# Moving the duplicated layer activations from SBUF to PSUM, sharing the layer accumulator banks with the MLP, and deferring the layer-1 ReLUs into the next step on ScalarE

A Trainium2 kernel in raw Bass, reviewed for correctness before it was run.

## The reference

~~~python
import numpy as np
import jax
import jax.numpy as jnp
def _softmax(x, axis=-1):
    return jax.nn.softmax(x, axis=axis)
def _gelu(x):
    return jax.nn.gelu(x, approximate=True)
def _silu(x):
    return jax.nn.silu(x)
def _sigmoid(x):
    return jax.nn.sigmoid(x)
def _layernorm(x, axis=-1, eps=1e-05):
    m = jnp.mean(x, axis=axis, keepdims=True)
    v = jnp.var(x, axis=axis, keepdims=True)
    return (x - m) / jnp.sqrt(v + eps)
def _scatter_add(tgt, idx, src, axis=0):
    return tgt.at[idx].add(src)
def _segment_sum(src, seg, n):
    return jax.ops.segment_sum(src, seg, n)
kernel_name = 'mk_dlrm_tower_d1_rec_r8_1eb9c9'
def setup_inputs(seed: int=0):
    np.random.seed(seed)
    _w = jnp.asarray
    def _rec_inputs():
        import jax
        import jax.numpy as jnp
        _tk = jax.random.key(seed)
        dense_ctx = jax.random.normal(jax.random.fold_in(_tk, 190), (1024, 16), jnp.float32)
        ids = jnp.stack([jax.random.randint(jax.random.fold_in(_tk, 200 + f), (1024,), 0, v, jnp.int32) for f, v in enumerate([125000, 1000, 1000, 125000, 1000, 125000, 12500, 1250, 1250, 125000, 1000, 1000, 12500, 12500, 12500, 1000, 1250, 125000, 1000, 1000, 125000, 1000, 125000, 1000, 125000, 125000, 12500, 1000, 1000, 125000, 1000, 12500, 1250, 12500, 125000, 12500, 12500, 125000, 125000])], axis=1)
        tbl_0 = 0.05 * jax.random.normal(jax.random.fold_in(_tk, 500 + 0), (125000, 16), jnp.float32)
        tbl_1 = 0.05 * jax.random.normal(jax.random.fold_in(_tk, 500 + 1), (1000, 16), jnp.float32)
        tbl_2 = 0.05 * jax.random.normal(jax.random.fold_in(_tk, 500 + 2), (1000, 16), jnp.float32)
        tbl_3 = 0.05 * jax.random.normal(jax.random.fold_in(_tk, 500 + 3), (125000, 16), jnp.float32)
        tbl_4 = 0.05 * jax.random.normal(jax.random.fold_in(_tk, 500 + 4), (1000, 16), jnp.float32)
        tbl_5 = 0.05 * jax.random.normal(jax.random.fold_in(_tk, 500 + 5), (125000, 16), jnp.float32)
        tbl_6 = 0.05 * jax.random.normal(jax.random.fold_in(_tk, 500 + 6), (12500, 16), jnp.float32)
        tbl_7 = 0.05 * jax.random.normal(jax.random.fold_in(_tk, 500 + 7), (1250, 16), jnp.float32)
        tbl_8 = 0.05 * jax.random.normal(jax.random.fold_in(_tk, 500 + 8), (1250, 16), jnp.float32)
        tbl_9 = 0.05 * jax.random.normal(jax.random.fold_in(_tk, 500 + 9), (125000, 16), jnp.float32)
        tbl_10 = 0.05 * jax.random.normal(jax.random.fold_in(_tk, 500 + 10), (1000, 16), jnp.float32)
        tbl_11 = 0.05 * jax.random.normal(jax.random.fold_in(_tk, 500 + 11), (1000, 16), jnp.float32)
        tbl_12 = 0.05 * jax.random.normal(jax.random.fold_in(_tk, 500 + 12), (12500, 16), jnp.float32)
        tbl_13 = 0.05 * jax.random.normal(jax.random.fold_in(_tk, 500 + 13), (12500, 16), jnp.float32)
        tbl_14 = 0.05 * jax.random.normal(jax.random.fold_in(_tk, 500 + 14), (12500, 16), jnp.float32)
        tbl_15 = 0.05 * jax.random.normal(jax.random.fold_in(_tk, 500 + 15), (1000, 16), jnp.float32)
        tbl_16 = 0.05 * jax.random.normal(jax.random.fold_in(_tk, 500 + 16), (1250, 16), jnp.float32)
        tbl_17 = 0.05 * jax.random.normal(jax.random.fold_in(_tk, 500 + 17), (125000, 16), jnp.float32)
        tbl_18 = 0.05 * jax.random.normal(jax.random.fold_in(_tk, 500 + 18), (1000, 16), jnp.float32)
        tbl_19 = 0.05 * jax.random.normal(jax.random.fold_in(_tk, 500 + 19), (1000, 16), jnp.float32)
        tbl_20 = 0.05 * jax.random.normal(jax.random.fold_in(_tk, 500 + 20), (125000, 16), jnp.float32)
        tbl_21 = 0.05 * jax.random.normal(jax.random.fold_in(_tk, 500 + 21), (1000, 16), jnp.float32)
        tbl_22 = 0.05 * jax.random.normal(jax.random.fold_in(_tk, 500 + 22), (125000, 16), jnp.float32)
        tbl_23 = 0.05 * jax.random.normal(jax.random.fold_in(_tk, 500 + 23), (1000, 16), jnp.float32)
        tbl_24 = 0.05 * jax.random.normal(jax.random.fold_in(_tk, 500 + 24), (125000, 16), jnp.float32)
        tbl_25 = 0.05 * jax.random.normal(jax.random.fold_in(_tk, 500 + 25), (125000, 16), jnp.float32)
        tbl_26 = 0.05 * jax.random.normal(jax.random.fold_in(_tk, 500 + 26), (12500, 16), jnp.float32)
        tbl_27 = 0.05 * jax.random.normal(jax.random.fold_in(_tk, 500 + 27), (1000, 16), jnp.float32)
        tbl_28 = 0.05 * jax.random.normal(jax.random.fold_in(_tk, 500 + 28), (1000, 16), jnp.float32)
        tbl_29 = 0.05 * jax.random.normal(jax.random.fold_in(_tk, 500 + 29), (125000, 16), jnp.float32)
        tbl_30 = 0.05 * jax.random.normal(jax.random.fold_in(_tk, 500 + 30), (1000, 16), jnp.float32)
        tbl_31 = 0.05 * jax.random.normal(jax.random.fold_in(_tk, 500 + 31), (12500, 16), jnp.float32)
        tbl_32 = 0.05 * jax.random.normal(jax.random.fold_in(_tk, 500 + 32), (1250, 16), jnp.float32)
        tbl_33 = 0.05 * jax.random.normal(jax.random.fold_in(_tk, 500 + 33), (12500, 16), jnp.float32)
        tbl_34 = 0.05 * jax.random.normal(jax.random.fold_in(_tk, 500 + 34), (125000, 16), jnp.float32)
        tbl_35 = 0.05 * jax.random.normal(jax.random.fold_in(_tk, 500 + 35), (12500, 16), jnp.float32)
        tbl_36 = 0.05 * jax.random.normal(jax.random.fold_in(_tk, 500 + 36), (12500, 16), jnp.float32)
        tbl_37 = 0.05 * jax.random.normal(jax.random.fold_in(_tk, 500 + 37), (125000, 16), jnp.float32)
        tbl_38 = 0.05 * jax.random.normal(jax.random.fold_in(_tk, 500 + 38), (125000, 16), jnp.float32)
        _rk = jax.random.fold_in(_tk, 7)
        W_top1 = 0.0606339 * jax.random.normal(jax.random.fold_in(_tk, 801), (272, 512), jnp.float32)
        W_top2 = 0.0441942 * jax.random.normal(jax.random.fold_in(_tk, 802), (512, 256), jnp.float32)
        W_top3 = 0.0625 * jax.random.normal(jax.random.fold_in(_tk, 803), (256, 1), jnp.float32)
        b_top1 = jnp.zeros((512,), jnp.float32)
        b_top2 = jnp.zeros((256,), jnp.float32)
        return (dense_ctx, ids, tbl_0, tbl_1, tbl_2, tbl_3, tbl_4, tbl_5, tbl_6, tbl_7, tbl_8, tbl_9, tbl_10, tbl_11, tbl_12, tbl_13, tbl_14, tbl_15, tbl_16, tbl_17, tbl_18, tbl_19, tbl_20, tbl_21, tbl_22, tbl_23, tbl_24, tbl_25, tbl_26, tbl_27, tbl_28, tbl_29, tbl_30, tbl_31, tbl_32, tbl_33, tbl_34, tbl_35, tbl_36, tbl_37, tbl_38, W_top1, b_top1, W_top2, b_top2, W_top3)
    dense_ctx, ids, tbl_0, tbl_1, tbl_2, tbl_3, tbl_4, tbl_5, tbl_6, tbl_7, tbl_8, tbl_9, tbl_10, tbl_11, tbl_12, tbl_13, tbl_14, tbl_15, tbl_16, tbl_17, tbl_18, tbl_19, tbl_20, tbl_21, tbl_22, tbl_23, tbl_24, tbl_25, tbl_26, tbl_27, tbl_28, tbl_29, tbl_30, tbl_31, tbl_32, tbl_33, tbl_34, tbl_35, tbl_36, tbl_37, tbl_38, W_top1, b_top1, W_top2, b_top2, W_top3 = _rec_inputs()
    def _L0_rec_setup():
        import jax, jax.numpy as jnp
        import numpy as np
        B, F0, D = (256, 39, 16)
        LAYER_SIZES = [128, 128, 128]
        key = jax.random.key(seed)
        ks = jax.random.split(key, 1 + 2 * len(LAYER_SIZES))
        inputs = jax.random.normal(ks[0], (B, F0, D), dtype=jnp.float32)
        out = {'inputs': inputs}
        field_nums = [F0]
        for i, size in enumerate(LAYER_SIZES):
            fk = field_nums[-1]
            fan_in = F0 * fk
            scale = np.sqrt(2.0 / (fan_in + size)).astype(np.float32)
            out[f'w{i}'] = jax.random.normal(ks[1 + 2 * i], (F0, fk, size), dtype=jnp.float32) * scale
            out[f'b{i}'] = jnp.zeros((size,), dtype=jnp.float32)
            field_nums.append(size // 2)
        return out
    _L0_rec_all = _L0_rec_setup()
    _L0_rec_in = {k: v for k, v in _L0_rec_all.items() if k in ('w0', 'w1', 'w2', 'b0', 'b1', 'b2')}
    del _L0_rec_all
    return {'dense_ctx': dense_ctx, 'ids': ids, 'tbl_0': tbl_0, 'tbl_1': tbl_1, 'tbl_2': tbl_2, 'tbl_3': tbl_3, 'tbl_4': tbl_4, 'tbl_5': tbl_5, 'tbl_6': tbl_6, 'tbl_7': tbl_7, 'tbl_8': tbl_8, 'tbl_9': tbl_9, 'tbl_10': tbl_10, 'tbl_11': tbl_11, 'tbl_12': tbl_12, 'tbl_13': tbl_13, 'tbl_14': tbl_14, 'tbl_15': tbl_15, 'tbl_16': tbl_16, 'tbl_17': tbl_17, 'tbl_18': tbl_18, 'tbl_19': tbl_19, 'tbl_20': tbl_20, 'tbl_21': tbl_21, 'tbl_22': tbl_22, 'tbl_23': tbl_23, 'tbl_24': tbl_24, 'tbl_25': tbl_25, 'tbl_26': tbl_26, 'tbl_27': tbl_27, 'tbl_28': tbl_28, 'tbl_29': tbl_29, 'tbl_30': tbl_30, 'tbl_31': tbl_31, 'tbl_32': tbl_32, 'tbl_33': tbl_33, 'tbl_34': tbl_34, 'tbl_35': tbl_35, 'tbl_36': tbl_36, 'tbl_37': tbl_37, 'tbl_38': tbl_38, 'W_top1': W_top1, 'b_top1': b_top1, 'W_top2': W_top2, 'b_top2': b_top2, 'W_top3': W_top3, 'L0_rec_w0': _L0_rec_in['w0'], 'L0_rec_w1': _L0_rec_in['w1'], 'L0_rec_w2': _L0_rec_in['w2'], 'L0_rec_b0': _L0_rec_in['b0'], 'L0_rec_b1': _L0_rec_in['b1'], 'L0_rec_b2': _L0_rec_in['b2']}
def reference(dense_ctx, ids, tbl_0, tbl_1, tbl_2, tbl_3, tbl_4, tbl_5, tbl_6, tbl_7, tbl_8, tbl_9, tbl_10, tbl_11, tbl_12, tbl_13, tbl_14, tbl_15, tbl_16, tbl_17, tbl_18, tbl_19, tbl_20, tbl_21, tbl_22, tbl_23, tbl_24, tbl_25, tbl_26, tbl_27, tbl_28, tbl_29, tbl_30, tbl_31, tbl_32, tbl_33, tbl_34, tbl_35, tbl_36, tbl_37, tbl_38, W_top1, b_top1, W_top2, b_top2, W_top3, L0_rec_w0, L0_rec_w1, L0_rec_w2, L0_rec_b0, L0_rec_b1, L0_rec_b2):
    import jax
    import jax.numpy as jnp
    def _L0_rec_ref(inputs, w0, w1, w2, b0, b1, b2):
        import jax, jax.numpy as jnp
        import numpy as np
        B, F0, D = (256, 39, 16)
        LAYER_SIZES = [128, 128, 128]
        x0 = inputs
        xk = inputs
        params = [(w0, b0), (w1, b1), (w2, b2)]
        n_layers = len(params)
        direct = []
        for idx, (W, b) in enumerate(params):
            z = jnp.einsum('bhd,bkd,hks->bsd', x0, xk, W) + b[None, :, None]
            z = jax.nn.relu(z)
            if idx != n_layers - 1:
                half = z.shape[1] // 2
                xk = z[:, :half, :]
                direct.append(z[:, half:, :])
            else:
                direct.append(z)
        logit = jnp.sum(jnp.concatenate(direct, axis=1), axis=-1)
        return logit
    e = jnp.stack([tbl_0[ids[:, 0]], tbl_1[ids[:, 1]], tbl_2[ids[:, 2]], tbl_3[ids[:, 3]], tbl_4[ids[:, 4]], tbl_5[ids[:, 5]], tbl_6[ids[:, 6]], tbl_7[ids[:, 7]], tbl_8[ids[:, 8]], tbl_9[ids[:, 9]], tbl_10[ids[:, 10]], tbl_11[ids[:, 11]], tbl_12[ids[:, 12]], tbl_13[ids[:, 13]], tbl_14[ids[:, 14]], tbl_15[ids[:, 15]], tbl_16[ids[:, 16]], tbl_17[ids[:, 17]], tbl_18[ids[:, 18]], tbl_19[ids[:, 19]], tbl_20[ids[:, 20]], tbl_21[ids[:, 21]], tbl_22[ids[:, 22]], tbl_23[ids[:, 23]], tbl_24[ids[:, 24]], tbl_25[ids[:, 25]], tbl_26[ids[:, 26]], tbl_27[ids[:, 27]], tbl_28[ids[:, 28]], tbl_29[ids[:, 29]], tbl_30[ids[:, 30]], tbl_31[ids[:, 31]], tbl_32[ids[:, 32]], tbl_33[ids[:, 33]], tbl_34[ids[:, 34]], tbl_35[ids[:, 35]], tbl_36[ids[:, 36]], tbl_37[ids[:, 37]], tbl_38[ids[:, 38]]], axis=1)
    z = _L0_rec_ref(e, L0_rec_w0, L0_rec_w1, L0_rec_w2, L0_rec_b0, L0_rec_b1, L0_rec_b2)
    z = z.reshape(z.shape[0], -1)
    h = jnp.concatenate([z, dense_ctx], axis=1)
    h = jnp.maximum(h @ W_top1 + b_top1, 0.0)
    h = jnp.maximum(h @ W_top2 + b_top2, 0.0)
    y = h @ W_top3
    return y
_drawn_inputs = setup_inputs
def setup_inputs(seed=0):
    import zlib
    import numpy as np
    out = dict(_drawn_inputs(seed))
    spreads = {'b_top1': (0.0, 2.0),
     'b_top2': (0.0, 2.0),
     'L0_rec_b0': (0.0, 0.353),
     'L0_rec_b1': (0.0, 0.532),
     'L0_rec_b2': (0.0, 0.8)}
    factors = {'tbl_0': 8.0,
     'tbl_1': 8.0,
     'tbl_2': 8.0,
     'tbl_3': 8.0,
     'tbl_4': 8.0,
     'tbl_5': 8.0,
     'tbl_6': 8.0,
     'tbl_7': 8.0,
     'tbl_8': 8.0,
     'tbl_9': 8.0,
     'tbl_10': 8.0,
     'tbl_11': 8.0,
     'tbl_12': 8.0,
     'tbl_13': 8.0,
     'tbl_14': 8.0,
     'tbl_15': 8.0,
     'tbl_16': 8.0,
     'tbl_17': 8.0,
     'tbl_18': 8.0,
     'tbl_19': 8.0,
     'tbl_20': 8.0,
     'tbl_21': 8.0,
     'tbl_22': 8.0,
     'tbl_23': 8.0,
     'tbl_24': 8.0,
     'tbl_25': 8.0,
     'tbl_26': 8.0,
     'tbl_27': 8.0,
     'tbl_28': 8.0,
     'tbl_29': 8.0,
     'tbl_30': 8.0,
     'tbl_31': 8.0,
     'tbl_32': 8.0,
     'tbl_33': 8.0,
     'tbl_34': 8.0,
     'tbl_35': 8.0,
     'tbl_36': 8.0,
     'tbl_37': 8.0,
     'tbl_38': 8.0,
     'L0_rec_w0': 8.0,
     'L0_rec_w1': 6.25,
     'L0_rec_w2': 4.829,
     'dense_ctx': 8.0}
    for name, (base, spread) in spreads.items():
        noise = np.random.default_rng([zlib.crc32(name.encode()), seed]).standard_normal(out[name].shape)
        drawn = base * np.exp(spread * noise) if base else spread * noise
        out[name] = jnp.asarray(drawn.astype(out[name].dtype))
    for name, factor in factors.items():
        out[name] = (out[name] * factor).astype(out[name].dtype)
    return out
~~~

## The kernel before

This version passed the check below.

~~~python
import concourse.bass as bass
from concourse import mybir
FP32 = mybir.dt.float32
FP32R = mybir.dt.float32r
I32 = mybir.dt.int32
ALU = mybir.AluOpType
ACT = mybir.ActivationFunctionType
AX = mybir.AxisListType
B, F, D, S = 1024, 39, 16, 128
HALF = S // 2
CHUNK = 128
CHUNKS = B // CHUNK
QS = 4
SB = CHUNK // QS
N = SB * D
STEPS = CHUNKS * QS
SHIFTS = (F + 1) // 2
SLOTS = S // F
ROWS0 = SLOTS * F
TILES0 = -(-SHIFTS // SLOTS)
LAST0 = (SHIFTS - SLOTS * (TILES0 - 1)) * F
TILES = (F + 1) // 2
LASTT = (F - 2 * (TILES - 1)) * HALF
GT = 4
GROUPS = {0: [(0, 4), (4, TILES0)], 1: [(a, a + GT) for a in range(0, TILES, GT)]}
GROUPS[2] = GROUPS[1]
SPLIT = {0: (0, 1), 1: (0, 1, 2), 2: (2,)}
G_FIRST = len(GROUPS[0]) + len(GROUPS[1])
G_STEP = G_FIRST + len(GROUPS[2])
K_FIRST = len(SPLIT[0]) + len(SPLIT[1])
K_STEP = K_FIRST + len(SPLIT[2])
RING = 4
HRING = 2
J1, J2, DENSE = 512, 256, 16
MN = 512
def rows_of(layer, tile):
    if layer == 0:
        return LAST0 if tile == TILES0 - 1 else ROWS0
    return LASTT if tile == TILES - 1 else S
def tile_at(layer, t, split):
    at = 0
    for l in range(3):
        for g, (a, b) in enumerate(GROUPS[l]):
            if (g in SPLIT[l]) == split:
                if l == layer and a <= t < b:
                    return at + t - a
                at += b - a
    return at
def build(nc, dense, ids, tables, wa, wb, w1, w2, biases, wt1, bt1, wt2, bt2, wt3, ident, out):
    def sb(name, shape, dt=FP32):
        return nc.alloc_sbuf_tensor(name, shape, dt)
    sem = nc.alloc_semaphore
    x0_dram = nc.dram_tensor("x0_scratch", [STEPS, 2 * F, N], FP32).ap()
    ids_all = sb("ids_all", [CHUNK, CHUNKS, F], I32)
    ids_now = sb("ids_now", [CHUNK, F], I32)
    emb = sb("emb", [CHUNK, F * D])
    x0t = sb("x0t", [F, QS, D, SB])
    eye = sb("eye", [128, 128])
    x0_rep = sb("x0_rep", [ROWS0, N])
    x0_shift = sb("x0_shift", [ROWS0, TILES0, N])
    x0_pair = sb("x0_pair", [S, 2, TILES, N])
    x_dup = {1: sb("x1_dup", [S, N]), 2: sb("x2_dup", [S, N])}
    direct01 = sb("direct01", [S, N])
    direct2 = sb("direct2", [S, N])
    logit01 = sb("logit01", [S, B])
    logit2 = sb("logit2", [S, B])
    prod_ptr = nc.sbuf_base
    prod = sb("prod", [S, RING, GT, N])
    low = nc.alloc_sbuf_tensor_at("low", [S, RING, GT, N], FP32R, offset=prod_ptr)
    high = sb("high", [S, HRING, GT, N], FP32R)
    n32, nsp = tile_at(3, 0, False), tile_at(3, 0, True)
    w_32 = sb("w_32", [S, n32, S])
    w_hi = sb("w_hi", [S, nsp, S], FP32R)
    w_lo = sb("w_lo", [S, nsp, S], FP32R)
    bias = sb("bias", [S, 3])
    bias_t1 = sb("bias_t1", [128, J1 // 128])
    bias_t2 = sb("bias_t2", [128, J2 // 128])
    w_t3 = sb("w_t3", [128, J2 // 128])
    stage = prod[:, :, :, :].rearrange("p r g n -> p (r g n)").rearrange("p (t s) -> p t s", s=S)
    STAGE = {0: 0, 1: 2 * TILES0, 2: 2 * TILES0 + TILES}
    even = x0_pair[:, 0, :, :].rearrange("p t n -> p (t n)")
    odd = x0_pair[:, 1, :, :].rearrange("p t n -> p (t n)")
    w_t1 = even[:, 0:3 * J1].rearrange("p (k j) -> p k j", k=3)
    w_t2 = even[:, 3 * J1:3 * J1 + 4 * J2].rearrange("p (k j) -> p k j", k=4)
    dense_t = even[0:DENSE, 3 * J1 + 4 * J2:3 * J1 + 4 * J2 + B]
    y_row = even[0:1, 3 * J1 + 4 * J2 + B:3 * J1 + 4 * J2 + 2 * B]
    dense_in = even[:, 3 * J1 + 4 * J2 + 2 * B:3 * J1 + 4 * J2 + 2 * B + CHUNKS * DENSE].rearrange(
        "p (c f) -> p c f", f=DENSE)
    h1 = odd[:, 0:4 * B].rearrange("p (m b) -> p m b", m=4)
    h2 = odd[:, 4 * B:6 * B].rearrange("p (m b) -> p m b", m=2)
    z_ps = {l: nc.alloc_psum_tensor(f"z{l}_ps", [S, N], FP32) for l in range(3)}
    tr_ps = [nc.alloc_psum_tensor(f"tr{i}_ps", [S, N], FP32) for i in range(2)]
    MR = 3
    mlp_ps = [nc.alloc_psum_tensor(f"mlp{i}_ps", [128, MN], FP32) for i in range(MR)]
    s_ids, s_idsc, s_eye, s_dense = sem("ids_loaded"), sem("ids_copied"), sem("eye_loaded"), sem("dense_loaded")
    s_w, s_bias, s_wz = sem("weights_loaded"), sem("biases_loaded"), sem("weights_zeroed")
    s_xz = sem("x0_pads_zeroed")
    s_ws, s_wp = sem("weights_summed"), sem("weights_ready")
    s_emb = sem("emb_gathered")
    s_tr, s_trc, s_scr = sem("transposed"), sem("transposes_copied"), sem("x0_stored")
    s_shift, s_pair = sem("shifts_loaded"), [sem("pairs_loaded_even"), sem("pairs_loaded_odd")]
    s_prod, s_used = sem("products_ready"), sem("products_used")
    s_hi, s_lo = sem("high_ready"), sem("low_ready")
    s_z = {l: sem(f"z{l}_ready") for l in range(3)}
    s_x = {1: sem("x1_ready"), 2: sem("x2_ready")}
    s_d = {l: sem(f"direct{l}_ready") for l in range(3)}
    s_sum01, s_sum2 = sem("direct01_summed"), sem("direct2_summed")
    s_wt = sem("mlp_weights_loaded")
    s_dtr, s_dtc = sem("dense_transposed"), sem("dense_copied")
    s_m, s_mr = sem("mlp_product_ready"), sem("mlp_relu_done")
    s_out = sem("y_stored")
    s_pe_note, s_pool_note = sem("transposes_begun"), sem("gathers_begun")
    def layers_of(c, q):
        if c is None:
            return (0, 1)
        return (2,) if q == QS - 1 and isinstance(c, int) and c == CHUNKS - 1 else (0, 2, 1)
    def start_of(c, q, layer):
        g, k = (0, 0) if c is None else (G_FIRST + G_STEP * q + G_STEP * QS * c, K_FIRST + K_STEP * q + K_STEP * QS * c)
        for l in layers_of(c, q):
            if l == layer:
                return g, k
            g, k = g + len(GROUPS[l]), k + len(SPLIT[l])
    def step_of(c, q, layer):
        return 0 if c is None else QS * c + (q + (0 if layer == 2 else 1))
    def slot_of(c, q, layer):
        last = isinstance(c, int) and c == CHUNKS - 1 and layers_of(c, q) == (2,)
        if c is None or last:
            return start_of(c, q, layer)
        return start_of(0, q, layer)
    block = nc.Block()
    with block:
        @block.sync
        def _(sp):
            sp.dma_start(ids_all[:, :, :], ids.rearrange("(c p) f -> p c f", p=CHUNK)).then_inc(s_ids, 16)
            sp.dma_start(eye[:, :], ident).then_inc(s_eye, 16)
            sp.wait_ge(s_wz, 1)
            full = ROWS0 * (TILES0 - 1)
            sp.dma_start(stage[0:ROWS0, 0:TILES0 - 1, :],
                         wa[0:full, :].rearrange("(t p) s -> p t s", p=ROWS0)).then_inc(s_w, 16)
            sp.dma_start(stage[0:LAST0, TILES0 - 1, :], wa[full:full + LAST0, :]).then_inc(s_w, 16)
            sp.dma_start(stage[F:ROWS0, TILES0, :], wb[F:ROWS0, :]).then_inc(s_w, 16)
            sp.dma_start(stage[0:ROWS0, TILES0 + 1:2 * TILES0 - 1, :],
                         wb[ROWS0:full, :].rearrange("(t p) s -> p t s", p=ROWS0)).then_inc(s_w, 16)
            sp.dma_start(stage[0:LAST0, 2 * TILES0 - 1, :], wb[full:full + LAST0, :]).then_inc(s_w, 16)
            for l, w in ((1, w1), (2, w2)):
                flat = w.rearrange("h k s -> (h k) s")
                n = S * (TILES - 1)
                sp.dma_start(stage[:, STAGE[l]:STAGE[l] + TILES - 1, :],
                             flat[0:n, :].rearrange("(t p) s -> p t s", p=S)).then_inc(s_w, 16)
                sp.dma_start(stage[0:LASTT, STAGE[l] + TILES - 1, :], flat[n:n + LASTT, :]).then_inc(s_w, 16)
            def row(i, r):
                return x0_dram[i, r, :]
            def load_shifts(i):
                for j in range(SLOTS):
                    tiles = len(range(j, SHIFTS, SLOTS))
                    at = row(i, j)
                    sp.dma_start(x0_shift[j * F:(j + 1) * F, 0:tiles, :],
                                 bass.AP(at.tensor, at.offset, [[N, F], [SLOTS * N, tiles], [1, N]])).then_inc(s_shift, 16)
                    sp.dma_start(x0_rep[j * F:(j + 1) * F, :], x0_dram[i, 0:F, :]).then_inc(s_shift, 16)
            def load_pairs(i, parity):
                for j in range(2):
                    tiles = len(range(j, F, 2))
                    at = row(i, j)
                    sp.dma_start(x0_pair[j * HALF:(j + 1) * HALF, parity, 0:tiles, :],
                                 bass.AP(at.tensor, at.offset, [[0, HALF], [2 * N, tiles], [1, N]])).then_inc(s_pair[parity], 16)
            def chunk(c):
                sp.wait_ge(s_scr, 32 * (c + 1))
                for q in range(QS):
                    i = QS * c + q
                    if not (isinstance(c, int) and i == 0):
                        if isinstance(c, int) and i == 1:
                            sp.wait_ge(s_prod, len(GROUPS[0]))
                        else:
                            sp.wait_ge(s_prod, G_STEP * i + (G_FIRST - 2 * G_STEP + len(GROUPS[0])))
                    load_shifts(i)
                    if not (isinstance(c, int) and i < 2):
                        sp.wait_ge(s_prod, G_STEP * i + (G_FIRST - 2 * G_STEP + len(GROUPS[0]) + len(GROUPS[2])))
                    load_pairs(i, q % 2)
            sp.wait_ge(s_xz, 1)
            chunk(0)
            with sp.Fori(1, CHUNKS) as c:
                chunk(c)
            sp.wait_ge(s_prod, start_of(CHUNKS - 1, QS - 2, 1)[0])
            sp.dma_start(dense_in, dense.rearrange("(c p) f -> p c f", p=CHUNK)).then_inc(s_dense, 16)
            sp.dma_start(w_t1[:, 0:2, :], wt1[0:2 * S, :].rearrange("(k p) j -> p k j", p=S)).then_inc(s_wt, 16)
            sp.dma_start(w_t1[0:DENSE, 2, :], wt1[2 * S:2 * S + DENSE, :]).then_inc(s_wt, 16)
            sp.dma_start(w_t2, wt2.rearrange("(k p) j -> p k j", p=128)).then_inc(s_wt, 16)
            sp.wait_ge(s_mr, 2 * 4 + 2 * 2 + 2)
            sp.dma_start(out.rearrange("b o -> o b"), y_row[:, :]).then_inc(s_out, 16)
            sp.wait_ge(s_out, 16)
        @block.gpsimd
        def _(pool):
            pool.wait_ge(s_ids, 16)
            def gather(c):
                nc.gpsimd.tensor_copy(ids_now[:, :], ids_all[:, c, :]).then_inc(s_idsc, 1)
                pool.wait_ge(s_idsc, c + 1)
                pool.sem_inc(s_pool_note, 1)
                for f in range(F):
                    pool.indirect_dma_start(emb[:, f * D:(f + 1) * D], None, tables[f][:, :],
                                            bass.IndirectOffsetOnAxis(ap=ids_now[:, f:f + 1], axis=0)).then_inc(s_emb, 16)
            def store(c):
                pool.wait_ge(s_trc, QS * (c + 1))
                for half in range(2):
                    dst = x0_dram[bass.ds(QS * c, QS), half * F:(half + 1) * F, :]
                    pool.dma_start(dst.rearrange("q f n -> f q n"),
                                   x0t[:, :, :, :].rearrange("f q d b -> f q (d b)")).then_inc(s_scr, 16)
            gather(0)
            store(0)
            with pool.Fori(1, CHUNKS) as c:
                pool.wait_ge(s_tr, QS * c)
                pool.wait_ge(s_emb, 16 * F * c)
                gather(c)
                store(c)
        @block.tensor
        def _(pe):
            def transposes(c):
                pe.wait_ge(s_emb, 16 * F * (c + 1))
                rows = emb[:, :].rearrange("b (f d) -> b d f", d=D)
                for r in range(4):
                    if not (isinstance(c, int) and c == 0 and r < 2):
                        pe.wait_ge(s_trc, 4 * c + r - 1)
                    pe.sem_inc(s_pe_note, 1)
                    for d in range(4):
                        last = nc.tensor.transpose(tr_ps[r % 2][0:F, d * CHUNK:(d + 1) * CHUNK],
                                                   rows[:, 4 * r + d, :], eye[:, :])
                    last.then_inc(s_tr, 1)
            def layer(l, c, q, step):
                g0, k0 = start_of(c, q, l)
                sg, sk = slot_of(c, q, l)
                if not (isinstance(step, int) and step == 0):
                    pe.wait_ge(s_d[l], step)
                k = 0
                last_tile = GROUPS[l][-1][1] - 1
                for g, (a, b) in enumerate(GROUPS[l]):
                    slot = (sg + g) % RING
                    if g in SPLIT[l]:
                        hslot = (sk + k) % HRING
                        pe.wait_ge(s_hi, k0 + k + 1)
                        for t in range(a, b):
                            n, at = rows_of(l, t), tile_at(l, t, True)
                            p = high[0:n, hslot, t - a, :]
                            nc.tensor.matmul(z_ps[l][:, :], w_hi[0:n, at, :], p, start=(t == 0), stop=False)
                            nc.tensor.matmul(z_ps[l][:, :], w_lo[0:n, at, :], p, start=False, stop=False)
                        pe.wait_ge(s_lo, k0 + k + 1)
                        for t in range(a, b):
                            n, at = rows_of(l, t), tile_at(l, t, True)
                            last = nc.tensor.matmul(z_ps[l][:, :], w_hi[0:n, at, :], low[0:n, slot, t - a, :],
                                                    start=False, stop=(t == last_tile))
                        k += 1
                    else:
                        pe.wait_ge(s_prod, g0 + g + 1)
                        for t in range(a, b):
                            n, at = rows_of(l, t), tile_at(l, t, False)
                            last = nc.tensor.matmul(z_ps[l][:, :], w_32[0:n, at, :], prod[0:n, slot, t - a, :],
                                                    start=(t == 0), stop=(t == last_tile))
                    last.then_inc(s_used, 1)
            pe.wait_ge(s_eye, 16)
            transposes(0)
            pe.wait_ge(s_wp, 1)
            layer(0, None, 0, 0)
            layer(1, None, 0, 0)
            def body(c, q):
                if q == 1 and not (isinstance(c, int) and c == CHUNKS - 1):
                    transposes(c + 1)
                for l in layers_of(c, q):
                    layer(l, c, q, step_of(c, q, l))
            with pe.Fori(0, CHUNKS - 1) as c:
                for q in range(QS):
                    body(c, q)
            for q in range(QS):
                body(CHUNKS - 1, q)
            pe.wait_ge(s_dense, 16)
            for r in range(2):
                for j in range(4):
                    last = nc.tensor.transpose(tr_ps[r][0:DENSE, j * CHUNK:(j + 1) * CHUNK],
                                               dense_in[:, 4 * r + j, :], eye[:, :])
                last.then_inc(s_dtr, 1)
            pe.wait_ge(s_wt, 48)
            pe.wait_ge(s_dtc, 2)
            pe.wait_ge(s_sum01, STEPS)
            pe.wait_ge(s_sum2, STEPS)
            n = 0
            for nb in range(B // MN):
                cols = slice(nb * MN, (nb + 1) * MN)
                for m in range(J1 // 128):
                    if n >= MR:
                        pe.wait_ge(s_mr, n - MR + 1)
                    ps = mlp_ps[n % MR]
                    js = slice(m * 128, (m + 1) * 128)
                    nc.tensor.matmul(ps[:, :], w_t1[:, 0, js], logit01[:, cols], start=True, stop=False)
                    nc.tensor.matmul(ps[:, :], w_t1[:, 1, js], logit2[:, cols], start=False, stop=False)
                    nc.tensor.matmul(ps[:, :], w_t1[0:DENSE, 2, js], dense_t[:, cols],
                                     start=False, stop=True).then_inc(s_m, 1)
                    n += 1
            for nb in range(B // MN):
                cols = slice(nb * MN, (nb + 1) * MN)
                pe.wait_ge(s_mr, 4 * (nb + 1))
                for m in range(J2 // 128):
                    pe.wait_ge(s_mr, n - MR + 1)
                    js = slice(m * 128, (m + 1) * 128)
                    for k in range(4):
                        last = nc.tensor.matmul(mlp_ps[n % MR][:, :], w_t2[:, k, js], h1[:, k, cols],
                                                start=(k == 0), stop=(k == 3))
                    last.then_inc(s_m, 1)
                    n += 1
            for nb in range(B // MN):
                cols = slice(nb * MN, (nb + 1) * MN)
                pe.wait_ge(s_mr, 8 + 2 * (nb + 1))
                pe.wait_ge(s_mr, n - MR + 1)
                for k in range(2):
                    last = nc.tensor.matmul(mlp_ps[n % MR][0:1, :], w_t3[:, k:k + 1], h2[:, k, cols],
                                            start=(k == 0), stop=(k == 1))
                last.then_inc(s_m, 1)
                n += 1
        @block.scalar
        def _(act):
            with nc.allow_non_contiguous_dma("one column of biases"):
                for l in range(3):
                    act.dma_start(bias[:, l:l + 1], biases[l].unsqueeze(1)).then_inc(s_bias, 16)
                act.dma_start(bias_t1[:, :], bt1.rearrange("(m p) -> p m", p=128)).then_inc(s_bias, 16)
                act.dma_start(bias_t2[:, :], bt2.rearrange("(m p) -> p m", p=128)).then_inc(s_bias, 16)
                act.dma_start(w_t3[:, :], wt3.rearrange("(m p) o -> p (m o)", p=128)).then_inc(s_bias, 16)
            def copy_transposes(c):
                if not (isinstance(c, int) and c == 0):
                    act.wait_ge(s_scr, 32 * c)
                for r in range(4):
                    act.wait_ge(s_tr, 4 * c + r + 1)
                    nc.scalar.copy(x0t[:, :, 4 * r:4 * r + 4, :],
                                   tr_ps[r % 2][0:F, :].rearrange("f (d q b) -> f q d b", d=4, q=QS)).then_inc(s_trc, 1)
            def round_high(l, g, c, q):
                g0, k0 = start_of(c, q, l)
                sg, sk = slot_of(c, q, l)
                k = SPLIT[l].index(g)
                a, b = GROUPS[l][g]
                n = ROWS0 if l == 0 else S
                act.wait_ge(s_prod, g0 + g + 1)
                if not (c is None and sk + k < HRING):
                    act.wait_ge(s_used, g0 + g - groups_back(c, q, l, g, HRING) + 1)
                nc.scalar.copy(high[0:n, (sk + k) % HRING, 0:b - a, :],
                               prod[0:n, (sg + g) % RING, 0:b - a, :]).then_inc(s_hi, 1)
            def groups_back(c, q, l, g, back):
                order = [(y, x) for y in (() if c is None else (0, 2, 1)) + layers_of(c, q) for x in range(len(GROUPS[y]))]
                here = at = max(n for n, x in enumerate(order) if x == (l, g))
                while back:
                    at -= 1
                    back -= order[at][1] in SPLIT[order[at][0]]
                return here - at
            def relus(l, c, q, step):
                g0, _ = start_of(c, q, l)
                act.wait_ge(s_used, g0 + len(GROUPS[l]))
                first = isinstance(step, int) and step == 0
                if l < 2:
                    if not first:
                        act.wait_ge(s_prod, G_STEP * step + (G_FIRST - G_STEP + (0 if l == 0 else len(GROUPS[0]) + len(GROUPS[2]))))
                    nc.scalar.activation(x_dup[l + 1][0:HALF, :], z_ps[l][0:HALF, :], ACT.Relu, bias=bias[0:HALF, l:l + 1])
                    nc.scalar.activation(x_dup[l + 1][HALF:S, :], z_ps[l][0:HALF, :], ACT.Relu,
                                         bias=bias[0:HALF, l:l + 1]).then_inc(s_x[l + 1], 1)
                    if not first:
                        act.wait_ge(s_sum01, step)
                    nc.scalar.activation(direct01[l * HALF:(l + 1) * HALF, :], z_ps[l][HALF:S, :], ACT.Relu,
                                         bias=bias[HALF:S, l:l + 1]).then_inc(s_d[l], 1)
                else:
                    if not first:
                        act.wait_ge(s_sum2, step)
                    nc.scalar.activation(direct2[:, :], z_ps[l][:, :], ACT.Relu, bias=bias[:, l:l + 1]).then_inc(s_d[l], 1)
            def flow(layers, c, q, before):
                for l in layers:
                    for g in range(len(GROUPS[l])):
                        if g in SPLIT[l]:
                            round_high(l, g, c, q)
                        if g == 0 and before:
                            relus(*before)
                    before = (l, c, q, step_of(c, q, l))
                    if c is None:
                        relus(*before)
                        before = None
                return before
            act.wait_ge(s_bias, 96)
            copy_transposes(0)
            flow((0, 1), None, 0, None)
            def body(c, q):
                if q == 1 and not (isinstance(c, int) and c == CHUNKS - 1):
                    copy_transposes(c + 1)
                relus(*flow(layers_of(c, q), c, q, None))
            with act.Fori(0, CHUNKS - 1) as c:
                for q in range(QS):
                    body(c, q)
            for q in range(QS):
                body(CHUNKS - 1, q)
            act.wait_ge(s_prod, start_of(CHUNKS - 1, QS - 2, 1)[0])
            for r in range(2):
                act.wait_ge(s_dtr, r + 1)
                nc.scalar.copy(dense_t[:, r * MN:(r + 1) * MN], tr_ps[r][0:DENSE, :]).then_inc(s_dtc, 1)
            n = 0
            for dst, b_col, m_tiles in ((h1, bias_t1, 4), (h2, bias_t2, 2)):
                for nb in range(B // MN):
                    for m in range(m_tiles):
                        act.wait_ge(s_m, n + 1)
                        nc.scalar.activation(dst[:, m, nb * MN:(nb + 1) * MN], mlp_ps[n % MR][:, :], ACT.Relu,
                                             bias=b_col[:, m:m + 1]).then_inc(s_mr, 1)
                        n += 1
            for nb in range(B // MN):
                act.wait_ge(s_m, n + 1)
                nc.scalar.copy(y_row[:, nb * MN:(nb + 1) * MN], mlp_ps[n % MR][0:1, :]).then_inc(s_mr, 1)
                n += 1
        @block.vector
        def _(dve):
            for t in (TILES0 - 1, TILES0, 2 * TILES0 - 1, STAGE[1] + TILES - 1):
                nc.vector.memset(stage[:, t, :], 0.0)
            nc.vector.memset(stage[:, STAGE[2] + TILES - 1, :], 0.0).then_inc(s_wz, 1)
            nc.vector.memset(x0_shift[:, TILES0 - 1, :], 0.0)
            nc.vector.memset(x0_pair[HALF:S, :, TILES - 1, :], 0.0).then_inc(s_xz, 1)
            dve.wait_ge(s_w, 9 * 16)
            nc.vector.tensor_tensor(stage[0:ROWS0, 0:TILES0, :], stage[0:ROWS0, 0:TILES0, :],
                                    stage[0:ROWS0, TILES0:2 * TILES0, :], ALU.add).then_inc(s_ws, 1)
            dve.wait_ge(s_ws, 1)
            def weights_of(split):
                for l in range(3):
                    n = ROWS0 if l == 0 else S
                    for g, (a, b) in enumerate(GROUPS[l]):
                        if (g in SPLIT[l]) == split:
                            at = tile_at(l, a, split)
                            yield stage[0:n, STAGE[l] + a:STAGE[l] + b, :], (slice(0, n), slice(at, at + b - a))
            for raw, at in weights_of(False):
                last = nc.vector.tensor_copy(w_32[at], raw)
            for raw, at in weights_of(True):
                last = nc.vector.tensor_copy(w_hi[at], raw)
            last.then_inc(s_ws, 1)
            dve.wait_ge(s_ws, 2)
            for raw, at in weights_of(True):
                last = nc.vector.tensor_tensor(w_lo[at], raw, w_hi[at].bitcast(FP32), ALU.subtract)
            last.then_inc(s_wp, 1)
            dve.wait_ge(s_wp, 1)
            def products(l, g, c, q, step, parity):
                g0, _ = start_of(c, q, l)
                sg, _ = slot_of(c, q, l)
                a, b = GROUPS[l][g]
                if not (c is None and sg + g < RING):
                    dve.wait_ge(s_used, g0 + g - RING + 1)
                slot = (sg + g) % RING
                if l == 0:
                    if g == 0:
                        dve.wait_ge(s_shift, 2 * SLOTS * 16 * (step + 1))
                    nc.vector.tensor_tensor(prod[0:ROWS0, slot, 0:b - a, :], x0_shift[:, a:b, :],
                                            x0_rep[:, :].unsqueeze(1).to_broadcast([ROWS0, b - a, N]),
                                            ALU.mult).then_inc(s_prod, 1)
                else:
                    if g == 0:
                        dve.wait_ge(s_x[l], step + 1)
                        if l == 1:
                            dve.wait_ge(s_pair[parity], 16 * (step + 2 - parity))
                    nc.vector.tensor_tensor(prod[:, slot, 0:b - a, :], x0_pair[:, parity, a:b, :],
                                            x_dup[l][:, :].unsqueeze(1).to_broadcast([S, b - a, N]),
                                            ALU.mult).then_inc(s_prod, 1)
            def low_parts(l, g, c, q):
                _, k0 = start_of(c, q, l)
                sg, sk = slot_of(c, q, l)
                k = SPLIT[l].index(g)
                a, b = GROUPS[l][g]
                n = ROWS0 if l == 0 else S
                slot = (sg + g) % RING
                dve.wait_ge(s_hi, k0 + k + 1)
                nc.vector.tensor_tensor(low[0:n, slot, 0:b - a, :], prod[0:n, slot, 0:b - a, :],
                                        high[0:n, (sk + k) % HRING, 0:b - a, :].bitcast(FP32), ALU.subtract).then_inc(s_lo, 1)
            def sum_direct(src, dst, step, ready, count):
                dve.wait_ge(ready, step + 1)
                nc.vector.tensor_reduce(dst[:, bass.ds(SB * step, SB)], src[:, :].rearrange("p (d b) -> p b d", d=D),
                                        AX.X, ALU.add).then_inc(count, 1)
            def flow(layers, c, q):
                due = None
                for l in layers:
                    step = step_of(c, q, l)
                    parity = 0 if c is None else (q + (0 if l == 2 else 1)) % 2
                    for g in range(len(GROUPS[l])):
                        products(l, g, c, q, step, parity)
                        if due:
                            low_parts(*due, c, q)
                        due = (l, g) if g in SPLIT[l] else None
                        if l == 2 and g == 1:
                            sum_direct(direct01, logit01, step, s_d[1], s_sum01)
                        if l == 1 and g == 1 and c is not None:
                            sum_direct(direct2, logit2, step - 1, s_d[2], s_sum2)
                    if c is None and due:
                        low_parts(*due, c, q)
                        due = None
            flow((0, 1), None, 0)
            def body(c, q):
                flow(layers_of(c, q), c, q)
            with dve.Fori(0, CHUNKS - 1) as c:
                for q in range(QS):
                    body(c, q)
            for q in range(QS):
                body(CHUNKS - 1, q)
            sum_direct(direct2, logit2, STEPS - 1, s_d[2], s_sum2)
def kernel(dense_ctx, ids, W_top1, b_top1, W_top2, b_top2, W_top3,
           L0_rec_w0, L0_rec_w1, L0_rec_w2, L0_rec_b0, L0_rec_b1, L0_rec_b2, **tables):
    import numpy as np
    import concourse.bacc as bacc
    from concourse.bass_utils import run_bass_kernel_spmd
    nc = bacc.Bacc("TRN2", target_bir_lowering=False, num_devices=1)
    arrays = {}
    def given(name, a):
        arrays[name] = np.ascontiguousarray(a)
        return nc.dram_tensor(name, arrays[name].shape, mybir.dt.from_np(arrays[name].dtype), kind="ExternalInput").ap()
    h = np.tile(np.arange(F), SHIFTS)
    k = (h + np.repeat(np.arange(SHIFTS), F)) % F
    w0 = np.asarray(L0_rec_w0)
    args = [given("dense_ctx", dense_ctx), given("ids", ids), [given(f"tbl_{f}", tables[f"tbl_{f}"]) for f in range(F)],
            given("w0_hk", w0[h, k]), given("w0_kh", w0[k, h]), given("w1", L0_rec_w1), given("w2", L0_rec_w2),
            [given("b0", L0_rec_b0), given("b1", L0_rec_b1), given("b2", L0_rec_b2)],
            given("w_top1", W_top1), given("b_top1", b_top1), given("w_top2", W_top2), given("b_top2", b_top2),
            given("w_top3", W_top3), given("identity", np.eye(128, dtype=np.float32))]
    out = nc.dram_tensor("y", (B, 1), FP32, kind="ExternalOutput").ap()
    build(nc, *args, out)
    r = run_bass_kernel_spmd(nc, [arrays], core_ids=[0])
    return r.results[0]["y"]
~~~

## The change

The change puts the two `x_dup` operands in PSUM, so that ScalarE writes these ReLU results to the memory it is closest to and VectorE reads only one SBUF tensor per product of layers 1 and 2. To free the banks, the closing MLP reuses the three layer accumulators `z_ps` once the last ReLU has read them. On ScalarE the layer-1 ReLU of a step now comes after the first rounding copy of the next step's layer 0. TensorE and VectorE therefore get layer 0 started before ScalarE waits for layer 1 to finish.

~~~diff
--- before.py
+++ after.py
@@ -58,9 +58,8 @@
     eye = sb("eye", [128, 128])
     x0_rep = sb("x0_rep", [ROWS0, N])
     x0_shift = sb("x0_shift", [ROWS0, TILES0, N])
     x0_pair = sb("x0_pair", [S, 2, TILES, N])
-    x_dup = {1: sb("x1_dup", [S, N]), 2: sb("x2_dup", [S, N])}
     direct01 = sb("direct01", [S, N])
     direct2 = sb("direct2", [S, N])
     logit01 = sb("logit01", [S, B])
     logit2 = sb("logit2", [S, B])
@@ -89,10 +88,11 @@
     h1 = odd[:, 0:4 * B].rearrange("p (m b) -> p m b", m=4)
     h2 = odd[:, 4 * B:6 * B].rearrange("p (m b) -> p m b", m=2)
     z_ps = {l: nc.alloc_psum_tensor(f"z{l}_ps", [S, N], FP32) for l in range(3)}
     tr_ps = [nc.alloc_psum_tensor(f"tr{i}_ps", [S, N], FP32) for i in range(2)]
-    MR = 3
-    mlp_ps = [nc.alloc_psum_tensor(f"mlp{i}_ps", [128, MN], FP32) for i in range(MR)]
+    x_dup = {l: nc.alloc_psum_tensor(f"x{l}_dup", [S, N], FP32) for l in (1, 2)}
+    mlp_ps = list(z_ps.values())
+    MR = len(mlp_ps)
     s_ids, s_idsc, s_eye, s_dense = sem("ids_loaded"), sem("ids_copied"), sem("eye_loaded"), sem("dense_loaded")
     s_w, s_bias, s_wz = sem("weights_loaded"), sem("biases_loaded"), sem("weights_zeroed")
     s_xz = sem("x0_pads_zeroed")
     s_ws, s_wp = sem("weights_summed"), sem("weights_ready")
@@ -275,8 +275,9 @@
                     last = nc.tensor.transpose(tr_ps[r][0:DENSE, j * CHUNK:(j + 1) * CHUNK],
                                                dense_in[:, 4 * r + j, :], eye[:, :])
                 last.then_inc(s_dtr, 1)
             pe.wait_ge(s_wt, 48)
+            pe.wait_ge(s_d[2], STEPS)
             pe.wait_ge(s_dtc, 2)
             pe.wait_ge(s_sum01, STEPS)
             pe.wait_ge(s_sum2, STEPS)
             n = 0
@@ -344,11 +345,10 @@
                 while back:
                     at -= 1
                     back -= order[at][1] in SPLIT[order[at][0]]
                 return here - at
-            def relus(l, c, q, step):
-                g0, _ = start_of(c, q, l)
-                act.wait_ge(s_used, g0 + len(GROUPS[l]))
+            def relus(l, groups, step):
+                act.wait_ge(s_used, groups)
                 first = isinstance(step, int) and step == 0
                 if l < 2:
                     if not first:
                         act.wait_ge(s_prod, G_STEP * step + (G_FIRST - G_STEP + (0 if l == 0 else len(GROUPS[0]) + len(GROUPS[2]))))
@@ -369,10 +369,10 @@
                         if g in SPLIT[l]:
                             round_high(l, g, c, q)
                         if g == 0 and before:
                             relus(*before)
-                    before = (l, c, q, step_of(c, q, l))
-                    if c is None:
+                    before = (l, start_of(c, q, l)[0] + len(GROUPS[l]), step_of(c, q, l))
+                    if c is None and l == 0:
                         relus(*before)
                         before = None
                 return before
             act.wait_ge(s_bias, 96)
@@ -380,14 +380,15 @@
             flow((0, 1), None, 0, None)
             def body(c, q):
                 if q == 1 and not (isinstance(c, int) and c == CHUNKS - 1):
                     copy_transposes(c + 1)
-                relus(*flow(layers_of(c, q), c, q, None))
+                flow(layers_of(c, q), c, q, (1, start_of(c, q, layers_of(c, q)[0])[0], QS * c + q))
             with act.Fori(0, CHUNKS - 1) as c:
                 for q in range(QS):
                     body(c, q)
             for q in range(QS):
                 body(CHUNKS - 1, q)
+            relus(2, start_of(CHUNKS - 1, QS - 1, 2)[0] + len(GROUPS[2]), STEPS - 1)
             act.wait_ge(s_prod, start_of(CHUNKS - 1, QS - 2, 1)[0])
             for r in range(2):
                 act.wait_ge(s_dtr, r + 1)
                 nc.scalar.copy(dense_t[:, r * MN:(r + 1) * MN], tr_ps[r][0:DENSE, :]).then_inc(s_dtc, 1)
~~~

## The check

The check is the build for the chip, then a run in the instruction-level simulator with its race detector on. The run must end, and the outputs must be finite and agree with the reference within bounds. The ways it can end:

A. it passes
B. a data race: two accesses to the same memory (SBUF, PSUM or DRAM) that nothing orders, a PSUM bank conflict among them
C. a semaphore race: a wait that different increments can meet, or an increment or clear that is not ordered with a wait and can change what the wait sees
D. deadlock or hang: instructions wait on each other for ever, whether the build finds the cycle, the simulator stops, or the run times out
E. NaN or inf turns up in an output or on the way
F. wrong values: finite, but they differ from the reference by more than the check allows
G. a read of memory that was never written or still holds another tile's data, or an access out of bounds
H. the build refuses the kernel: no space, an operand or instruction that the hardware rules do not allow, or a check of the builder such as low-precision accumulation
I. the chip stops the program with an error

## The review, before the run

**PSUM space.** `z_ps` takes three banks, `tr_ps` two and the new `x_dup` two. Each is [128, 512] fp32, exactly one 2 KiB bank. That is seven of eight, and no two tensors share a bank.

**Operand rules.** `products` multiplies `x0_pair` (SBUF) by `x_dup[l]` (PSUM, broadcast) into SBUF. That is one PSUM input, which the Trainium skill's PSUM page allows. ScalarE writes fp32 to PSUM, and the shift from partitions 0–63 to 64–127 was there before. The two activations fill all 128 rows, so nothing unwritten is read.

**`x_dup` ordering.** ScalarE writes it and VectorE reads it after `dve.wait_ge(s_x[l], step + 1)`.
- For l = 0 at step s, the overwrite waits for `s_prod` ≥ 12s − 5, which is the end of layer 1 of step s−1 (7 + 12(s−1)).
- For l = 1 the wait is 12s + 2, the end of layer 2 of step s−1.

**ReLU counts.** Body number i = `QS * c + q` opens with `relus(1, 7 + 12i, i)`, and layer 1 of step i ends at group 7 + 12i.
- Bodies 0 to 31 give 32 layer-1 ReLUs.
- Layer 0 has one in the prologue and 31 in bodies.
- Layer 2 has 31 in bodies, plus the explicit `relus(2, …, STEPS - 1)`.
- The value that `flow` returns is now dropped. Each body's last layer is picked up by the next body or by that explicit call.

**First trip.** Step 0 of layer 1 is now symbolic, so `first` is false. The waits become `s_prod` ≥ 2 and `s_sum01` ≥ 0, both already met. Layer 2 already used zero-valued loop waits.

**`high` ring.** `round_high(0, 0)` now runs before the layer-1 ReLU, whose `s_used` wait used to cover it. Its own wait must suffice. `groups_back` gives 4, so it waits for `s_used` ≥ g0 − 3, the end of group (1,1). That group used the same slot, 1. Group (0,1) reuses slot 0 of (1,2) with the matching wait. `s_used` for a split group implies `s_lo`, so VectorE's reads of `high` are finished too.

**Deadlock.** This deserves the least trust, so one body is traced.
- VectorE issues products (0,0), products (0,1) and low (0,0). It then blocks in products (2,0) on `s_x[2]`.
- ScalarE needs only products (0,0) and old groups for `round_high(0, 0)`. It then runs `relus(1)`, which needs the previous body's TensorE work and `s_sum01` ≥ i. Both come from earlier work.
- That releases products (2,0), then low (0,1), then the end of layer 0 on TensorE.
- `relus(0)` also needs `s_sum01` ≥ i+1. VectorE supplies it after products (2,1), waiting only on `s_d[1]`.
- TensorE reaches layer 1 last and needs `s_d[1]` ≥ i+1, already given in this body.
- At q = 1 the transposes precede this on both engines and depend on gathers, stores and the previous body, never on the deferred ReLU.
- In the last body (layer 2 alone), group 0 is not split, so `relus(1)` runs at once. VectorE's `s_x[2]` and `s_d[1]` waits for 32 are met.

**`direct01`.** The upper half for step i is written after `s_sum01` ≥ i. The sum waits for `s_d[1]` ≥ i+1, and the lower half was written earlier on ScalarE. The next lower-half write waits for that sum.

**`z_ps` and the MLP.** Within the loop, TensorE restarts a bank only after `pe.wait_ge(s_d[l], step)`. Before the MLP, `pe.wait_ge(s_d[2], STEPS)` covers the last read of all three banks, because layer 2's final ReLU is ScalarE's last. Each group opens with `start=True`. `MR` stays 3, so the `s_mr` waits are unchanged.

**SBUF.** Removing 4 KiB per partition moves `prod` down, and `low` follows through `prod_ptr`. The reuse of `x0_pair` by the MLP is untouched.

**Numerics.** `x_dup` stays fp32, and the matmul splitting is unchanged.

Chances: A 0.89, B 0.03, C 0.01, D 0.03, E 0.005, F 0.01, G 0.01, H 0.01, I 0.005.
Forecast: A

## The result

The version passed the check.

## Which parts matter

Each of these was run through the same check:

- the change without its part at lines 279 to 279 (from `pe.wait_ge(s_dtc, 2)`) of the kernel before: passed the check

## Why

The version passed, so each ordering below held in the simulator with its race detector on. The explanation comes from the code. One part was also tested by leaving it out.

**Accumulator banks reused by the MLP.** `mlp_ps = list(z_ps.values())` makes the first MLP matmuls overwrite banks that ScalarE's last ReLUs read. The added `pe.wait_ge(s_d[2], STEPS)` orders this, but the run without it also passed.

The lines already there give the same order. The last VectorE sum, `sum_direct(direct2, logit2, STEPS - 1, s_d[2], s_sum2)`, waits for `s_d[2]` ≥ 32. TensorE's `pe.wait_ge(s_sum2, STEPS)` therefore cannot pass before the final layer-2 ReLU has read `z_ps[2]`.

In the same way `pe.wait_ge(s_sum01, STEPS)` implies `s_d[1]` ≥ 32, which covers `z_ps[1]`. For `z_ps[0]` the order rests on ScalarE's queue, because its last ReLU precedes the last layer-1 ReLU. `pe.wait_ge(s_dtc, 2)` also stands behind all three, since the dense copies follow the last ReLU on ScalarE. The added wait is redundant. No run removed the others.

**`x_dup` in PSUM.** VectorE reads it after `dve.wait_ge(s_x[l], step + 1)`. ScalarE overwrites it only after a count of finished products:
- For layer 0 at step s the threshold is 12s − 5, the start of that step's layer-0 groups, so layer 1 of step s−1 is done.
- For layer 1 it is 12s + 2, past layer 2 of step s−1.

Each `products` call of layers 1 and 2 has one PSUM tensor input, `x_dup`; layer 0 has none. The banks number 3 + 2 + 2 = 7. Keeping three separate MLP banks as well would have needed ten, more than the eight in PSUM (not run).

**The deferred ReLU.** Body i opens with `(1, start_of(c, q, layers_of(c, q)[0])[0], QS * c + q)`, which is group count 7 + 12i and step i. Bodies 0 to 31 supply all 32 layer-1 ReLUs. Each body now drops its last `before`, so the layer-2 ReLU of the last body needs `relus(2, start_of(CHUNKS - 1, QS - 1, 2)[0] + len(GROUPS[2]), STEPS - 1)`. Without that call `s_d[2]` would stop at 31, and VectorE's last sum would wait for 32 for ever (not run).

**Progress within a body.** In bodies 0 to 30 VectorE's order is products (0,0), products (0,1), low (0,0), products (2,0), low (0,1). Products (2,0) waits for `s_x[2]`, which the layer-1 ReLU raises. ScalarE issues that ReLU right after `round_high` of (0,0), which needs only products (0,0) and older work.

Moving it behind the layer-0 ReLU would close a cycle. The layer-0 ReLU needs TensorE's layer 0, that needs low (0,1), and low (0,1) stands behind products (2,0) in VectorE's code (not run).

**The `high` ring.** `round_high` of (0,0) now runs ahead of the ReLU whose `s_used` wait used to come first. Its own wait is exact. Group (0,0) takes slot 1, last used by (1,1) four groups earlier, and `groups_back` yields `s_used` ≥ g0 − 3, the end of (1,1). A threshold one group lower would no longer cover (1,1) by itself. The same count is also implied by `round_high`'s wait for `s_prod` ≥ g0 + 1, because products (0,0) waits on VectorE for `s_used` ≥ g0 − RING + 1, which is g0 − 3 (neither was run with a lower threshold).

The evidence does not show whether the reordering or the PSUM placement made the kernel faster.

## On a chip

No chip run is shown, so speed and real engine overlap remain open. The Trainium skill's PSUM page says that two engines in one bank and quadrant raise an error rather than stall; the code gives each PSUM tensor a full bank and orders sharing by semaphores. The release of `z_ps[0]` also leans on ScalarE running in order, which that page supports by calling its queue strict FIFO.

## The review in hindsight

The forecast was right. The deciding step was the trace of one body, which found that `round_high(0, 0)` needs "only products (0,0) and old groups", so the deferred ReLU does not wait on this body's later work and can release products (2,0). The ring count ("it waits for `s_used` ≥ g0 − 3, the end of group (1,1)") closed the other place where the reordering removed an earlier wait.

One point was incomplete. The review said that "`pe.wait_ge(s_d[2], STEPS)` covers the last read of all three banks". That is true, but the run without the line passed too. The review did not follow `pe.wait_ge(s_sum2, STEPS)` back through `sum_direct`, which already waits on `s_d[2]`. Doing so would have shown that the safety of the bank reuse does not depend on the new line.

## What to carry to other kernels

When an operation is deferred past another on one engine, recheck the moved-ahead instruction's own waits, because the deferred one's wait no longer protects it. Count the increments through the last trip, where a deferred operation may need an explicit tail call. When buffers are merged, follow every wait back through its producer's waits: here a wait on the last sum already implied the ReLU that released the bank, and the run without the direct wait passed.
